# A change to a kernel

A Trainium2 kernel in raw Bass. Each change is traced through the code before it is run; then its result is given, and at the end why.

## The inputs

From the reference program:

~~~python
kernel_name = 'mk_recurrent_d2_jaxref_r8_09d4a2'
~~~

The reference program's inputs, by name, type and shape:

~~~text
L0_attn_x: float32 [1, 1024, 256]
L0_attn_wq: float32 [256, 16, 128]
L0_attn_wk: float32 [256, 16, 128]
L0_attn_wv: float32 [256, 16, 128]
L0_attn_wo: float32 [16, 128, 256]
L0_attn_q_scale: float32 [128]
L0_attn_k_scale: float32 [128]
L0_ffn_router_w: float32 [32, 256]
L0_ffn_e_bias: float32 [32]
L0_ffn_W_gate: float32 [32, 256, 128]
L0_ffn_W_up: float32 [32, 256, 128]
L0_ffn_W_down: float32 [32, 128, 256]
L0_ffn_shared_gate: float32 [256, 256]
L0_ffn_shared_up: float32 [256, 256]
L0_ffn_shared_down: float32 [256, 256]
L1_attn_Wq: float32 [256, 128]
L1_attn_Wk: float32 [256, 128]
L1_attn_Wkg1: float32 [256, 16]
L1_attn_Wkg2: float32 [16, 128]
L1_attn_bkg2: float32 [128]
L1_attn_Wv: float32 [256, 256]
L1_attn_Wg: float32 [256, 256]
L1_attn_bg: float32 [256]
L1_attn_Wo: float32 [256, 256]
L1_attn_ln1_w: float32 [256]
L1_attn_ln2_w: float32 [256]
L1_attn_W1: float32 [256, 704]
L1_attn_W3: float32 [256, 704]
L1_attn_W2: float32 [704, 256]
L1_ffn_router_w: float32 [256, 64]
L1_ffn_router_bias: float32 [64]
L1_ffn_wg: float32 [64, 256, 64]
L1_ffn_wu: float32 [64, 256, 64]
L1_ffn_wd: float32 [64, 64, 256]
L1_ffn_swg: float32 [2, 256, 256]
L1_ffn_swu: float32 [2, 256, 256]
L1_ffn_swd: float32 [2, 256, 256]
~~~

## The kernel

This version passes the check below. Parts that the changes do not touch are left out, as marked.

~~~python
import concourse.bass as bass
import numpy as np
from concourse import mybir
from contextlib import ExitStack
F32 = mybir.dt.float32
F16 = mybir.dt.float16
ALU = mybir.AluOpType
ACT = mybir.ActivationFunctionType
AX = mybir.AxisListType
P = 128
T = 1024
NT = T // P
D = 256
DC = D // P
HALF = 512
LN_EPS = 1e-5
H, HD = 16, 128
RMS_EPS0 = 1e-6
WSCALE = 64.0
E0, NG0, GE0, TKG0, K0, I0 = 32, 8, 4, 3, 4, 128
CAP = int(np.ceil(1.25 * T / E0))
# ... lines 22 to 25 left out
GH, GK, GV = 16, 8, 16
# ... lines 27 to 29 left out
E1, F1, K1 = 64, 64, 4
# ... lines 31 to 33 left out
class Chain:
    def __init__(self, engine, done):
        self.engine, self.done, self.count = engine, done, 0
    def __call__(self, instruction):
        self.count += 1
        instruction.then_inc(self.done, 1)
        self.engine.wait_ge(self.done, self.count)
# ... lines 41 to 45 left out
def identities(nc, env):
    ident, ident16 = env["sb"]("ident", [P, P], F32), env["sb"]("ident16", [P, P], F16)
    env.update(ident=ident, ident16=ident16)
    done = env["sem"]("ident_done")
    with nc.Block() as block:
        @block.gpsimd
        def _(pool):
            chain = Chain(pool, done)
            for m in (ident, ident16):
# ... lines 55 to 57 left out
def band(pool, chain, out, first, pattern, channel_multiplier, width):
    chain(pool.memset(out, 1.0))
    chain(pool.affine_select(out=out, in_=out, compare_op=ALU.is_ge, fill=0.0, base=first, pattern=pattern,
                             channel_multiplier=channel_multiplier))
    chain(pool.affine_select(out=out, in_=out, compare_op=ALU.is_ge, fill=0.0, base=width - 1 - first,
                             pattern=[[-step, n] for step, n in pattern], channel_multiplier=-channel_multiplier))
def mixture_masks(nc, env, sb):
    ones16 = sb("ones16", [P, P], F16)
    upper16 = sb("upper16", [P, P], F16)
    steps = sb("steps", [P, CAP], F32)
    slot_expert = sb("slot_expert", [P, ST, E0], F32)
    env.update(ones16=ones16, upper16=upper16, steps=steps, slot_expert=slot_expert)
    done = env["sem"]("masks_done")
    with nc.Block() as block:
        @block.gpsimd
        def _(pool):
# ... lines 74 to 77 left out
            chain(pool.iota(steps[:, :], [[1, CAP]], base=1, channel_multiplier=0,
                            allow_small_or_imprecise_dtypes=True))
            band(pool, chain, slot_expert[:, :, :], 0, [[P, ST], [-CAP, E0]], 1, CAP)
def head_masks(nc, env, sb):
    spread = sb("spread", [P, GK, P], F16)
    gather_h = sb("gather_h", [P, GK, P], F32)
    env.update(spread=spread, gather_h=gather_h)
    done = env["sem"]("head_masks_done")
    with nc.Block() as block:
        @block.gpsimd
        def _(pool):
# ... lines 89 to 95 stand in the diff
        mv = local.enter_context(nc.sbuf_tensor(tag + "_mv", [P, NT, 2], F32))
        var = local.enter_context(nc.sbuf_tensor(tag + "_var", [P, NT], F32))
        std = local.enter_context(nc.sbuf_tensor(tag + "_std", [P, NT], F32))
        inv = local.enter_context(nc.sbuf_tensor(tag + "_inv", [P, NT], F32))
        stats_done, mv_done, var_ready, std_ready = (sem(tag + s) for s in ("_st", "_mv", "_var", "_std"))
        inv_done, xn_ready, xT_ready, evac_done = (sem(tag + s) for s in ("_inv", "_xn", "_xT", "_ev"))
        with nc.Block() as block:
            @block.vector
            def _(dve):
# ... lines 105 to 116 left out
                for n in range(NT):
                    dve.tensor_scalar(xn[:, n, :], x[:, n, :], mv[:, n, 0:1], inv[:, n:n + 1],
                                      ALU.subtract, ALU.mult).then_inc(xn_ready, 1)
            @block.scalar
            def _(act):
                act.wait_ge(var_ready, 1)
                act.activation(std[:, :], var[:, :], ACT.Sqrt).then_inc(std_ready, 1)
                for n in range(NT):
                    act.wait_ge(xT_ready, n + 1)
                    act.activation(xnT[:, :, n * P:(n + 1) * P],
                                   psum[:, n % 2, 0:D].rearrange("p (c t) -> p c t", c=DC),
                                   ACT.Copy).then_inc(evac_done, 1)
            @block.tensor
            def _(pe):
                for n in range(NT):
                    pe.wait_ge(xn_ready, n + 1)
# ... lines 133 to 140 stand in the diff
    with nc.Block() as block:
        @block.vector
        def _(dve):
            for i, (x, high, low) in enumerate(pairs):
                dve.tensor_copy(high, x).then_inc(done, 1)
                dve.wait_ge(done, i + 1)
                dve.tensor_tensor(low, x, high, ALU.subtract)
def top_k_mask(dve, chain, scores, k, best, named, replaced, mask):
# ... lines 149 to 156 left out
def route0(nc, env, router_w, e_bias):
    sem, psum, ident = env["sem"], env["psum"], env["ident"]
    xnT, ones16, upper16, steps = env["xnT"], env["ones16"], env["upper16"], env["steps"]
    member, wk_h, wk_l = env["member"], env["wk_h"], env["wk_l"]
    with ExitStack() as local:
        def tmp(name, shape, dt=F32):
            return local.enter_context(nc.sbuf_tensor("r0_" + name, shape, dt))
        rw, rwT, bias = tmp("rw", [E0, D]), tmp("rwT", [P, DC, E0]), tmp("bias", [P, E0])
# ... lines 165 to 169 left out
        sel16 = tmp("sel16", [P, NT, E0], F16)
        w, wsum, winv = tmp("w", [P, NT, E0]), tmp("wsum", [P, NT]), tmp("winv", [P, NT])
        keep, place = tmp("keep", [P, NT, E0]), tmp("place", [P, NT, E0])
        loaded = [sem("r0_ld0"), sem("r0_ld1")]
# ... lines 174 to 178 left out
        with nc.Block() as block:
            @block.sync
            def _(sp):
                sp.dma_start(rw[:, :], router_w).then_inc(loaded[0], 16)
                sp.dma_start(bias[:, :], e_bias.partition_broadcast(P)).then_inc(loaded[1], 16)
            @block.tensor
            def _(pe):
                pe.wait_ge(loaded[0], 16)
                for c in range(DC):
                    last = pe.transpose(turned[:, c, :], rw[:, c * P:(c + 1) * P], ident[0:E0, 0:E0])
                last.then_inc(rwT_ready, 1)
                pe.wait_ge(rwT_done, 1)
                for n in range(NT):
                    for c in range(DC):
                        last = pe.matmul(logits[:, n, :], xnT[:, c, n * P:(n + 1) * P], rwT[:, c, :],
# ... lines 194 to 202 left out
            def _(act):
                act.wait_ge(rwT_ready, 1)
                act.activation(rwT[:, :, :], turned, ACT.Copy).then_inc(rwT_done, 1)
# ... lines 206 to 208 left out
            def _(dve):
                chain = Chain(dve, dve_done)
                dve.wait_ge(prob_ready, 1)
                dve.wait_ge(loaded[1], 16)
                chain(dve.tensor_tensor(sc[:, :, :], prob[:, :, :], bcast(bias[:, :], 1, NT), ALU.add))
                pair = sc[:, :, :].rearrange("p n (g a b) -> p (n g) a b", a=2, b=2)
                chain(dve.tensor_tensor(hi2[:, :, :], pair[:, :, :, 0], pair[:, :, :, 1], ALU.max))
                chain(dve.tensor_tensor(lo2[:, :, :], pair[:, :, :, 0], pair[:, :, :, 1], ALU.min))
# ... lines 217 to 240 left out
                chain(dve.tensor_tensor(wk_l[:, :, :], w[:, :, :], wk_h[:, :, :], ALU.subtract))
                for n in range(NT):
                    chain(dve.tensor_tensor(member[:, n, :, :], bcast(place[:, n, :], 2, CAP),
                                            bcast(steps[:, :], 1, E0), ALU.is_equal))
def experts0(nc, env, w_gate, w_up, w_down):
    sem, psum = env["sem"], env["psum"]
# ... lines 247 to 250 left out
    with ExitStack() as local:
        def tmp(name, shape, dt=F32):
            return local.enter_context(nc.sbuf_tensor("e0_" + name, shape, dt))
# ... lines 254 to 257 left out
        with nc.Block() as block:
            @block.tensor
            def _(pe):
                for c in range(DC):
                    for k, (at, size) in enumerate(cuts):
                        bank = c * len(cuts) + k
                        for n in range(NT):
                            slots = member[:, n, :, :].rearrange("p e c -> p (e c)")[:, at:at + size]
# ... lines 266 to 277 left out
            def _(act):
                for c in range(DC):
                    for k, (at, size) in enumerate(cuts):
                        bank = c * len(cuts) + k
                        act.wait_ge(gathered, bank + 1)
                        act.activation(xgT[:, c, at:at + size], psum[:, bank, 0:size], ACT.Copy).then_inc(xg_done, 1)
# ... lines 284 to 290 left out
        wd = [tmp(f"wd{b}", [P, D]) for b in range(2)]
# ... lines 292 to 296 left out
        gu_ready, silu_done, h_ready, y_ready, y_done = (sem("e0_" + s) for s in ("gu", "si", "h", "y", "yd"))
# ... lines 298 to 349 left out
def combine0(nc, env, shared_gate, shared_up, shared_down):
    sem, psum, ident = env["sem"], env["psum"], env["ident"]
    member, yT, w_slot, xnT, gate0 = (env[k] for k in ("member", "yT", "w_slot", "xnT", "gate0"))
    ident16 = env["ident16"]
    IC = IS // P
    with ExitStack() as local:
        def tmp(name, shape, dt=F32):
            return local.enter_context(nc.sbuf_tensor("c0_" + name, shape, dt))
# ... lines 358 to 361 left out
        loaded = [sem(f"c0_ld{i}") for i in range(3)]
        wT_ready, wT_done, gu_ready, silu_done, h_ready = (sem("c0_" + s) for s in ("wT", "wTd", "gu", "si", "h"))
# ... lines 364 to 408 left out
        y_ready, yh_done, yl_done, m_ready, m_done, o_ready, o_done = (
            sem("c1_" + s) for s in ("y", "yh", "yl", "m", "md", "o", "od"))
        mcuts = [(0, 8), (8, ST - 8)]
        with nc.Block() as block:
            @block.tensor
            def _(pe):
# ... lines 415 to 420 left out
                for n in range(NT):
                    slots = member[:, n, :, :].rearrange("p e c -> p (e c)")
                    for k, (at, size) in enumerate(mcuts):
                        step = 2 * n + k
# ... lines 425 to 467 left out
def mixture0(nc, env, w):
    with ExitStack() as local:
        def tmp(name, shape, dt=F32):
            return local.enter_context(nc.sbuf_tensor(name, shape, dt))
# ... lines 472 to 482 left out
def store_tokens(nc, env, tag, out, tile):
    stored = env["sem"](tag + "_stored")
# ... lines 485 to 489 left out
def attention0(nc, env, w):
    sem, psum, ident, ident16 = env["sem"], env["psum"], env["ident"], env["ident16"]
# ... lines 492 to 505 left out
    KT = NT
    PROB = 4096.0
    S_BANK, T_BANK, O_BANK, SIDE_BANKS = 0, 4, 6, (7, 6)
    with ExitStack() as local:
        def tmp(name, shape, dt=F32):
            return local.enter_context(nc.sbuf_tensor("a0_" + name, shape, dt))
        wf = [tmp(f"wf{b}", [P, DC, 3, HD]) for b in range(2)]
        w_h = [tmp(f"wh{b}", [P, DC, 3, HD], F16) for b in range(2)]
        w_l = [tmp(f"wl{b}", [P, DC, 3, HD], F16) for b in range(2)]
# ... lines 515 to 530 left out
        w_loaded = [sem(f"a0_wld{b}") for b in range(2)]
# ... lines 532 to 546 left out
        with nc.Block() as block:
# ... lines 548 to 562 left out
            def _(pool):
# ... lines 564 to 572 left out
                def split_weights(t, b, loads):
# ... lines 574 to 577 left out
                    flat, high = (x.rearrange("p c j d -> p (c j d)") for x in (wf[b][:, :, :, :], w_h[b][:, :, :, :]))
# ... lines 579 to 594 left out
                def split_parts(t, b):
                    later = not isinstance(t, int) or t >= 2
                    kinds = [(i, kind, g) for i, (kind, g) in enumerate(SIDE) if kind != "qk"]
                    for k, (i, kind, g) in enumerate(kinds):
                        pool.wait_ge(side_free, NS * t + i + 1)
                        if kind == "turn":
                            if g == 0 and later:
                                pool.wait_ge(s_ready, QT * (t - 1))
                            at = (slice(None), g // 2, slice((g % 2) * HALF, (g % 2 + 1) * HALF))
                            whole, high, low = qkT_f[at], qkT_h[b][at], qkT_l[b][at]
                        else:
                            if g == 0 and later:
                                pool.wait_ge(pv_ready, 2 * t - 2)
                            whole, high, low = (x[:, 4 * g:4 * g + 4, :].rearrange("p n d -> p (n d)")
# ... lines 609 to 624 left out
            def _(pe):
                def side(t, s, b):
# ... lines 627 to 638 left out
                    else:
# ... lines 640 to 643 left out
                        for k in range(tiles):
                            n = g * tiles + k
                            dst = out[:, k * cols:(k + 1) * cols]
                            for c in range(DC):
                                xh, xl = (x[:, c, n * P:(n + 1) * P] for x in (xT_h, xT_l))
                                wh, wl = (x[b][:, c, j0:j1, :].rearrange("p j d -> p (j d)") for x in (w_h, w_l))
# ... lines 650 to 722 left out
            def _(act):
                def side(t, s, b):
# ... lines 725 to 736 left out
                    elif kind == "turn":
                        j, at = g // 2, (g % 2) * HALF
                        if g == 0 and (later or t > 0):
                            act.wait_ge(qkT_ready, 4 * t)
                        act.activation(qkT_f[:, j, at:at + HALF], bank, ACT.Copy,
                                       scale=qk_scale[:, j:j + 1]).then_inc(side_free, 1)
                    else:
                        if g == 0 and (later or t > 0):
                            act.wait_ge(v_ready, 2 * t)
                        act.activation(v_f[:, 4 * g:4 * g + 4, :].rearrange("p n d -> p (n d)"), bank, ACT.Copy,
                                       scale=1.0 / WSCALE).then_inc(side_free, 1)
# ... lines 748 to 754 left out
                def turned(t, m):
# ... lines 756 to 759 left out
                    src = psum[:, T_BANK:T_BANK + 2, :].rearrange("p a (k q) -> p a k q", k=KT)
# ... lines 761 to 792 left out
            def _(dve):
# ... lines 794 to 819 left out
                def outputs(t, g):
                    dve.wait_ge(o_high, 2 * t + g + 1)
                    at = (slice(None), bass.ds(t, 1), slice(g * HALF, (g + 1) * HALF))
# ... lines 823 to 841 left out
def project0(nc, env, w):
    sem, psum = env["sem"], env["psum"]
    oT_h, oT_l, x, gate0 = (env[k] for k in ("oT_h", "oT_l", "x", "gate0"))
    with ExitStack() as local:
        def tmp(name, shape, dt=F32):
            return local.enter_context(nc.sbuf_tensor("p0_" + name, shape, dt))
        HQ = 4
        wf = [tmp(f"wf{b}", [P, HQ, D]) for b in range(2)]
        wo_h, wo_l = tmp("wo_h", [P, H, D], F16), tmp("wo_l", [P, H, D], F16)
        sg = [tmp(f"sg{b}", [P, D]) for b in range(2)]
        loaded = [sem(f"p0_ld{b}") for b in range(2)]
        wh_ready, w_ready, y_ready, sg_ready, x_ready = (sem("p0_" + s) for s in ("wh", "w", "y", "sg", "x"))
        wo = w["L0_attn_wo"].rearrange("h d e -> d h e")
        with nc.Block() as block:
# ... lines 856 to 862 left out
            def _(act):
                for q in range(H // HQ):
                    act.wait_ge(loaded[q % 2], 16 * (q // 2 + 1))
                    act.activation(wo_h[:, q * HQ:(q + 1) * HQ, :], wf[q % 2][:, :, :], ACT.Copy,
                                   scale=WSCALE).then_inc(wh_ready, 1)
# ... lines 868 to 894 left out
def gated_linear_attention(nc, env, w):
    sem, psum, ident = env["sem"], env["psum"], env["ident"]
    xn, s1 = env["xn"], env["s1"]
    KD = GH * GK
    G1 = 16
    FT = -(-HID // P)
    with ExitStack() as outer:
        def keep(name, shape, dt=F32):
            return outer.enter_context(nc.sbuf_tensor("g1_" + name, shape, dt))
# ... lines 904 to 910 left out
        def rms_turned(tag, source, which, xT):
            ss_done, ms_done, rt_done, inv_done, xr_ready, t_ready, evac = (
# ... lines 913 to 949 left out
        with ExitStack() as local:
            def tmp(name, shape, dt=F32):
                return local.enter_context(nc.sbuf_tensor("g1_" + name, shape, dt))
# ... lines 953 to 958 left out
            loads = [(wq, w["L1_attn_Wq"]), (wk, w["L1_attn_Wk"]), (wg1, w["L1_attn_Wkg1"]), (wv, w["L1_attn_Wv"]),
                     (wg, w["L1_attn_Wg"])]
            w_loaded = [sem(f"g1_wl{i}") for i in range(len(loads) + 3)]
# ... lines 962 to 976 left out
            q_ready, mid_ready, mid_done, z_ready, v_ready, g_ready = (sem("g1_" + s) for s in ("q", "m", "md", "z", "v", "g"))
# ... lines 978 to 1059 left out
            STEPS = 2 * GK
            with nc.Block() as block:
# ... lines 1062 to 1104 left out
                def _(act):
                    for cv in range(2):
                        act.wait_ge(o_step, 8 * (cv + 1))
                        act.activation(oT[:, cv, :], psum[:, 4 + 2 * cv:6 + 2 * cv, :].rearrange("p a b -> p (a b)"),
                                       ACT.Copy).then_inc(oT_done, 1)
            t_ready, o_done = sem("g3_t"), sem("g3_o")
            with nc.Block() as block:
                @block.tensor
                def _(pe):
                    for n in range(NT):
# ... lines 1115 to 1118 left out
                        last.then_inc(t_ready, 1)
                @block.scalar
                def _(act):
                    for n in range(NT):
                        act.wait_ge(t_ready, n + 1)
                        act.activation(o[:, n, :].rearrange("p (h c d) -> p c d h", c=2, d=8),
                                       psum[:, n % 2, 0:D].rearrange("p (c d h) -> p c d h", c=2, d=8), ACT.Copy).then_inc(o_done, 1)
        with ExitStack() as local:
            def tmp(name, shape, dt=F32):
                return local.enter_context(nc.sbuf_tensor("g4_" + name, shape, dt))
# ... lines 1129 to 1132 left out
            wo_loaded, dve_done, sq_done, rt_done, og_ready, t_ready, evac, y_ready, s_done = (
                sem("g4_" + s) for s in ("wl", "d", "sq", "rt", "og", "t", "e", "y", "s"))
            oh = o[:, :, :].rearrange("p n (h d) -> p (n h) d", h=GH)
            with nc.Block() as block:
# ... lines 1137 to 1140 left out
                def _(dve):
# ... lines 1142 to 1144 left out
                    chain(dve.tensor_tensor(oh, oh, bcast(mean[:, :], 2, GV), ALU.subtract))
# ... lines 1146 to 1152 left out
                    for n in range(NT):
                        dve.wait_ge(y_ready, n + 1)
                        dve.tensor_tensor(s1[:, n, :], psum[:, 2 + n % 2, 0:D], xn[:, n, :], ALU.add).then_inc(s_done, 1)
                @block.scalar
                def _(act):
# ... lines 1158 to 1161 left out
                    for n in range(NT):
                        act.wait_ge(t_ready, n + 1)
                        act.activation(ogT[:, :, n * P:(n + 1) * P], psum[:, n % 2, 0:D].rearrange("p (c t) -> p c t", c=DC),
                                       ACT.Copy).then_inc(evac, 1)
                @block.tensor
                def _(pe):
                    pe.wait_ge(og_ready, 1)
                    pe.wait_ge(wo_loaded, 16)
                    for n in range(NT):
                        if n >= 2:
                            pe.wait_ge(evac, n - 1)
                        for c in range(DC):
                            last = pe.transpose(psum[:, n % 2, c * P:(c + 1) * P], o[:, n, c * P:(c + 1) * P], ident[:, :])
                        last.then_inc(t_ready, 1)
                    for n in range(NT):
# ... lines 1177 to 1182 left out
                        last.then_inc(y_ready, 1)
        with ExitStack() as local:
            def tmp(name, shape, dt=F32):
                return local.enter_context(nc.sbuf_tensor("m1_" + name, shape, dt))
# ... lines 1187 to 1192 left out
            loaded = [sem(f"m1_l{i}") for i in range(4)]
            gu_ready, silu_done, h_ready, y_ready, y_done = (sem("m1_" + s) for s in ("gu", "si", "h", "y", "yd"))
            with nc.Block() as block:
                @block.sync
                def _(sp):
                    sp.dma_start(w1[:, :, :], w["L1_attn_W1"].rearrange("(c p) n -> p c n", p=P)).then_inc(loaded[0], 16)
                    sp.dma_start(w3[:, :, :], w["L1_attn_W3"].rearrange("(c p) n -> p c n", p=P)).then_inc(loaded[1], 16)
                    sp.dma_start(w2[:, 0:FT - 1, :], w["L1_attn_W2"][0:(FT - 1) * P, :].rearrange("(f p) n -> p f n", p=P)).then_inc(loaded[2], 16)
                    sp.dma_start(w2[0:REST, FT - 1, :], w["L1_attn_W2"][(FT - 1) * P:HID, :]).then_inc(loaded[3], 16)
                steps = [(f, half) for f in range(FT) for half in range(2)]
                @block.tensor
                def _(pe):
                    pe.wait_ge(loaded[0], 16)
                    pe.wait_ge(loaded[1], 16)
                    for s, (f, half) in enumerate(steps):
                        rows = min(P, HID - f * P)
                        if s >= 2:
                            pe.wait_ge(h_ready, s - 1)
# ... lines 1211 to 1214 left out
                        last.then_inc(gu_ready, 1)
                    pe.wait_ge(h_ready, len(steps))
                    pe.wait_ge(loaded[2], 16)
                    pe.wait_ge(loaded[3], 16)
                    for n in range(NT):
# ... lines 1220 to 1225 left out
                        last.then_inc(y_ready, 1)
                @block.scalar
                def _(act):
                    for s, (f, half) in enumerate(steps):
                        rows = min(P, HID - f * P)
                        act.wait_ge(gu_ready, s + 1)
                        if s >= 2:
                            act.wait_ge(h_ready, s - 1)
                        act.activation(sg[0:rows, s % 2, :], psum[0:rows, 2 * (s % 2), :], ACT.Silu).then_inc(silu_done, 1)
                @block.vector
                def _(dve):
                    for s, (f, half) in enumerate(steps):
                        rows = min(P, HID - f * P)
                        dve.wait_ge(silu_done, s + 1)
                        dve.tensor_tensor(hT[0:rows, f, half * HALF:(half + 1) * HALF], psum[0:rows, 2 * (s % 2) + 1, :],
                                          sg[0:rows, s % 2, :], ALU.mult).then_inc(h_ready, 1)
                    for n in range(NT):
                        dve.wait_ge(y_ready, n + 1)
                        dve.tensor_tensor(s1[:, n, :], s1[:, n, :], psum[:, 4 + n % 4, 0:D], ALU.add).then_inc(y_done, 1)
def route1(nc, env, router_w, router_bias, comb_dram):
    sem, psum, ident, xnT = env["sem"], env["psum"], env["ident"], env["xnT"]
    with ExitStack() as local:
        def tmp(name, shape, dt=F32):
            return local.enter_context(nc.sbuf_tensor("r1_" + name, shape, dt))
        rw, bias = tmp("rw", [P, DC, E1]), tmp("bias", [P, E1])
        es, er, sel = tmp("es", [P, NT, E1 + 8]), tmp("er", [P, NT, E1 + 8]), tmp("sel", [P, NT, E1])
        best, named = tmp("best", [P, NT, 8]), tmp("named", [P, NT, 8])
        shifted, prob, comb = tmp("shifted", [P, NT, E1]), tmp("prob", [P, NT, E1]), tmp("comb", [P, NT, E1])
        top, total = tmp("top", [P, NT]), tmp("total", [P, NT])
        combT = tmp("combT", [E1, T])
        loaded = [sem(f"r1_ld{i}") for i in range(2)]
        logits_ready, dve_done, exp_ready, comb_ready, t_ready, ct_ready, stored = (
            sem("r1_" + s) for s in ("lg", "d", "ex", "cb", "t", "ct", "st"))
        logits = psum[:, 0, :].rearrange("p (n e) -> p n e", n=NT)
# ... lines 1260 to 1266 stand in the diff
                sp.wait_ge(stored, 16)
            @block.tensor
            def _(pe):
                pe.wait_ge(loaded[0], 16)
                for n in range(NT):
                    for c in range(DC):
                        last = pe.matmul(logits[:, n, :], xnT[:, c, n * P:(n + 1) * P], rw[:, c, :],
# ... lines 1274 to 1276 left out
                for n in range(NT):
                    last = pe.transpose(psum[0:E1, 2 + n // 4, (n % 4) * P:(n % 4 + 1) * P], comb[:, n, :], ident[:, :])
                last.then_inc(t_ready, 1)
            @block.scalar
            def _(act):
                act.wait_ge(dve_done, 2)
                act.activation(prob[:, :, :], shifted[:, :, :], ACT.Exp).then_inc(exp_ready, 1)
                act.wait_ge(t_ready, 1)
                act.activation(combT[:, :], psum[0:E1, 2:4, :].rearrange("p a b -> p (a b)"), ACT.Copy).then_inc(ct_ready, 1)
            @block.vector
            def _(dve):
                chain = Chain(dve, dve_done)
                dve.wait_ge(logits_ready, 1)
                dve.wait_ge(loaded[1], 16)
                chain(dve.reduce_max(top[:, :], logits, AX.X))
                chain(dve.tensor_tensor(shifted[:, :, :], logits, bcast(top[:, :], 2, E1), ALU.subtract))
# ... lines 1293 to 1298 left out
                chain(dve.tensor_tensor(prob[:, :, :], prob[:, :, :], bcast(total[:, :], 2, E1), ALU.mult))
                chain(dve.tensor_tensor(prob[:, :, :], prob[:, :, :], sel[:, :, :], ALU.mult))
                chain(dve.reduce_sum(total[:, :], prob[:, :, :], AX.X))
                chain(dve.reciprocal(total[:, :], total[:, :]))
                dve.tensor_tensor(comb[:, :, :], prob[:, :, :], bcast(total[:, :], 2, E1), ALU.mult).then_inc(comb_ready, 1)
def mixture1(nc, env, w, out):
    sem, psum, ident = env["sem"], env["psum"], env["ident"]
# ... lines 1306 to 1312 stand in the diff
        def tmp(name, shape, dt=F32):
# ... lines 1314 to 1322 stand in the diff
        h_h = [tmp(f"hh{b}", [P, HALF], F16) for b in range(4)]
        h_l = [tmp(f"hl{b}", [P, HALF], F16) for b in range(4)]
# ... lines 1325 to 1420 stand in the diff
                        pe.wait_ge(g_ready, n - 1)
                    for c in range(DC):
                        last = pe.transpose(psum[:, 4 + n % 2, c * P:(c + 1) * P], yT[:, c, n * P:(n + 1) * P], ident[:, :])
# ... lines 1424 to 1438 stand in the diff
                    hs = 2 * s + half
                    act.wait_ge(h_ready, hs + 1)
# ... lines 1441 to 1463 stand in the diff
                        last = act.activation(yT[:, c, half * HALF:(half + 1) * HALF], psum[:, 2 * c + half, :], ACT.Copy,
                                              scale=1.0 / WSCALE)
                    last.then_inc(y_ready, 1)
                for n in range(NT):
                    act.wait_ge(t_ready, n + 1)
                    if n >= 2:
                        act.wait_ge(p_ready, n - 1)
                    act.activation(gate1[n % 2][:, :], psum[:, 4 + n % 2, 0:D], ACT.Silu).then_inc(g_ready, 1)
            @block.gpsimd
            def _(pool):
                with pool.Fori(0, PAIRS // 2) as i:
                    for b in range(2):
                        for half in range(2):
                            pool.wait_ge(silu_ready, 2 * (2 * i + b + 2) + half + 1)
                            if half == 0:
                                pool.wait_ge(cb_loaded[b], 32 * i + 32)
                            pool.tensor_tensor(sg[half][:, :], sg[half][:, :], cb[b][:, half * HALF:(half + 1) * HALF],
# ... lines 1481 to 1490 stand in the diff
                        dve.wait_ge(mixed, hs - 3)
                    else:
                        dve.wait_ge(silu_ready, hs + 1)
                    if not (isinstance(s, int) and s == 0):
                        dve.wait_ge(hl_ready, hs - 1)
                    dve.scalar_tensor_tensor(hf[half][:, :], psum[:, 5 + 2 * half, :], 1.0 / WSCALE, sg[half][:, :],
                                             ALU.mult, ALU.mult).then_inc(h_ready, 1)
                def low(s, b, half):
                    hs = 2 * s + half
# ... lines 1500 to 1514 stand in the diff
                    dve.wait_ge(p_ready, n + 1)
                    dve.tensor_tensor(x[:, n, :], x[:, n, :], prod[n % 2][:, :], ALU.add).then_inc(x_ready, 1)
    store_tokens(nc, env, "out", out, x)
def program(nc, w, out):
    with ExitStack() as ctx:
        def sb(name, shape, dt):
            return ctx.enter_context(nc.sbuf_tensor(name, shape, dt))
        in_use = []
        def sem(name):
            in_use.append(nc.alloc_semaphore(name=name))
            return in_use[-1]
        env = {"sem": sem, "sb": sb}
        env["psum"] = ctx.enter_context(nc.psum_tensor("psum", [P, 8, HALF], F32))
# ... lines 1528 to 1534 left out
        with ExitStack() as layer0:
            def tmp(name, shape, dt):
                return layer0.enter_context(nc.sbuf_tensor(name, shape, dt))
            env["gate0"] = tmp("gate0", [P, NT, D], F32)
            env["xT_h"], env["xT_l"] = tmp("xT_h", [P, DC, T], F16), tmp("xT_l", [P, DC, T], F16)
            with ExitStack() as norm:
                env["xn"] = norm.enter_context(nc.sbuf_tensor("xn0", [P, NT, D], F32))
                env["xnT"] = xnT = norm.enter_context(nc.sbuf_tensor("xnT0", [P, DC, T], F32))
                layer_norm(nc, env, "ln0", x, env["xn"], xnT)
                split16(nc, env, "xT0", [(xnT[:, :, :], env["xT_h"][:, :, :], env["xT_l"][:, :, :])])
                mixture0(nc, env, w)
            env["oT_h"], env["oT_l"] = tmp("oT_h", [P, H, T], F16), tmp("oT_l", [P, H, T], F16)
            attention0(nc, env, w)
            project0(nc, env, w)
        nc.clear_and_free_semaphores(in_use)
# ... lines 1550 to 1556 stand in the diff
    + ["L0_ffn_" + k for k in ("router_w", "e_bias", "W_gate", "W_up", "W_down", "shared_gate", "shared_up", "shared_down")] \
    + ["L1_attn_" + k for k in ("Wq", "Wk", "Wkg1", "Wkg2", "bkg2", "Wv", "Wg", "bg", "Wo", "ln1_w", "ln2_w", "W1", "W3", "W2")] \
    + ["L1_ffn_" + k for k in ("router_w", "router_bias", "wg", "wu", "wd", "swg", "swu", "swd")]
def kernel(**inputs):
    import concourse.bacc as bacc
    from concourse.bass_utils import run_bass_kernel_spmd
    nc = bacc.Bacc("TRN2", target_bir_lowering=False, num_devices=1)
    arrays, aps = {}, {}
# ... lines 1565 to 1572 left out
~~~

## The check

Each version is built for the chip and then run in the instruction-level simulator with its race detector on. The run must end, and the outputs must be finite and agree with the reference within bounds. A version can fail by a data race, a semaphore race, a deadlock, NaN or inf, wrong values, a read of memory that it has not written, or a refusal by the build. The simulator fills memory that was never written with NaN and refuses most reads of bytes that still belong to an earlier tile.

## Change 1, to the kernel above

~~~diff
--- before.py
+++ after.py
@@ -89,7 +89,7 @@
             chain = Chain(pool, done)
             band(pool, chain, spread[:, :, :], 0, [[GH * GK, GK], [1, P]], -GK, GK)
             band(pool, chain, gather_h[:, :, :], 0, [[GH * GK, GK], [-GK, P]], 1, GK)
-def layer_norm(nc, env, tag, x, xn, xnT):
+def layer_norm(nc, env, tag, x, xn, xnT, interleaved=False):
     sem, ident, psum = env["sem"], env["ident"], env["psum"]
     with ExitStack() as local:
         stats = local.enter_context(nc.sbuf_tensor(tag + "_stats", [P, NT, 6], F32))
@@ -133,8 +133,8 @@
                     if n >= 2:
                         pe.wait_ge(evac_done, n - 1)
                     for c in range(DC):
-                        last = pe.transpose(psum[:, n % 2, c * P:(c + 1) * P], xn[:, n, c * P:(c + 1) * P],
-                                            ident[:, :])
+                        channels = xn[:, n, c::DC] if interleaved else xn[:, n, c * P:(c + 1) * P]
+                        last = pe.transpose(psum[:, n % 2, c * P:(c + 1) * P], channels, ident[:, :])
                     last.then_inc(xT_ready, 1)
 def split16(nc, env, tag, pairs):
     done = env["sem"](tag + "_high")
@@ -1260,7 +1260,7 @@
         with nc.Block() as block:
             @block.sync
             def _(sp):
-                sp.dma_start(rw[:, :, :], router_w.rearrange("(c p) e -> p c e", p=P)).then_inc(loaded[0], 16)
+                sp.dma_start(rw[:, :, :], router_w.rearrange("(p c) e -> p c e", p=P)).then_inc(loaded[0], 16)
                 sp.dma_start(bias[:, :], router_bias.partition_broadcast(P)).then_inc(loaded[1], 16)
                 sp.wait_ge(ct_ready, 1)
                 sp.dma_start(comb_dram, combT[:, :]).then_inc(stored, 16)
@@ -1306,7 +1306,6 @@
     xnT, x, s1 = env["xnT"], env["x"], env["s1"]
     PAIRS = E1 // 2
     STEPS = PAIRS + SH1 // P
-    NW = 3 * DC
     comb_dram = nc.dram_tensor("comb_by_expert", [E1, T], F32, kind="Internal").ap()
     route1(nc, env, w["L1_ffn_router_w"], w["L1_ffn_router_bias"], comb_dram)
     with ExitStack() as local:
@@ -1314,9 +1313,12 @@
             return local.enter_context(nc.sbuf_tensor("e1_" + name, shape, dt))
         xT_h, xT_l = tmp("xTh", [P, DC, T], F16), tmp("xTl", [P, DC, T], F16)
         split16(nc, env, "e1_x", [(xnT[:, :, :], xT_h[:, :, :], xT_l[:, :, :])])
-        wf = [tmp(f"wf{b}", [P, NW, P]) for b in range(2)]
-        w_h = [tmp(f"wh{b}", [P, NW, P], F16) for b in range(2)]
-        w_l = [tmp(f"wl{b}", [P, NW, P], F16) for b in range(2)]
+        gu_f = [tmp(f"guf{b}", [P, 2, 2, DC, F1]) for b in range(2)]
+        gu_h = [tmp(f"guh{b}", [P, 2, DC, P], F16) for b in range(2)]
+        gu_l = [tmp(f"gul{b}", [P, 2, DC, P], F16) for b in range(2)]
+        dn_f = [tmp(f"dnf{b}", [P, DC, P]) for b in range(2)]
+        dn_h = [tmp(f"dnh{b}", [P, DC, P], F16) for b in range(2)]
+        dn_l = [tmp(f"dnl{b}", [P, DC, P], F16) for b in range(2)]
         cb = [tmp(f"cb{b}", [P, T]) for b in range(2)]
         sg = [tmp(f"sg{b}", [P, HALF]) for b in range(2)]
         hf = [tmp(f"hf{b}", [P, HALF]) for b in range(2)]
@@ -1325,96 +1327,108 @@
         yT = tmp("yT", [P, DC, T])
         gate1 = [tmp(f"gate{b}", [P, D]) for b in range(2)]
         prod = [tmp(f"prod{b}", [P, D]) for b in range(2)]
-        w_loaded = [sem(f"e1_wl{b}") for b in range(2)]
+        gu_loaded = [sem(f"e1_gl{b}") for b in range(2)]
+        dn_loaded = [sem(f"e1_dl{b}") for b in range(2)]
         cb_loaded = [sem(f"e1_cl{b}") for b in range(2)]
-        (wh_ready, w_ready, gu_ready, silu_ready, mixed, h_ready, hh_ready, hl_ready, down_done, y_ready,
-         t_ready, g_ready, p_ready, x_ready, stored) = (sem("e1_" + s) for s in (
-             "wh", "w", "gu", "si", "mi", "h", "hh", "hl", "dn", "y", "t", "g", "p", "x", "st"))
-        LOADS = 5 * 16
+        (guh_ready, gul_ready, dnh_ready, dnl_ready, gu_ready, silu_ready, mixed, h_ready, hh_ready, hl_ready,
+         down_done, y_ready, t_ready, g_ready, p_ready, x_ready) = (sem("e1_" + s) for s in (
+             "gh", "gl", "dh", "dl", "gu", "si", "mi", "h", "hh", "hl", "dn", "y", "t", "g", "p", "x"))
+        GU_LOADS = 2 * 16
         wg, wu, wd = (w["L1_ffn_" + k] for k in ("wg", "wu", "wd"))
         swg, swu, swd = (w["L1_ffn_" + k] for k in ("swg", "swu", "swd"))
-        def steps(engine, step):
-            for s in range(2):
-                step(s, s, False)
-            with engine.Fori(0, PAIRS // 2) as i:
-                for b in range(2):
-                    step(2 * i + 2 + b, b, True)
-            for s in range(STEPS - 2, STEPS):
-                step(s, s % 2, False)
         with nc.Block() as block:
             @block.sync
             def _(sp):
-                def load_shared(q, b):
+                def load_shared_gate_up(q, b):
                     e, at = q // 2, (q % 2) * P
                     for j, src in enumerate((swg, swu)):
-                        for c in range(DC):
-                            sp.dma_start(wf[b][:, DC * j + c, :], src[e, c * P:(c + 1) * P, at:at + P]).then_inc(w_loaded[b], 16)
-                    sp.dma_start(wf[b][:, 2 * DC:, :].rearrange("p c d -> p (c d)"), swd[e, at:at + P, :]).then_inc(w_loaded[b], 16)
-                def load_routed(pair, b):
+                        sp.dma_start(gu_f[b][:, j, :, :, :].rearrange("p e c f -> p (e c f)").rearrange("p (c f) -> p c f", c=DC),
+                                     src[e, :, at:at + P].rearrange("(p c) f -> p c f", p=P)).then_inc(gu_loaded[b], 16)
+                def load_shared_down(q, b):
+                    e, at = q // 2, (q % 2) * P
+                    sp.dma_start(dn_f[b][:, :, :].rearrange("p c d -> p (c d)"), swd[e, at:at + P, :]).then_inc(dn_loaded[b], 16)
+                def load_gate_up(pair, b):
                     for j, src in enumerate((wg, wu)):
-                        for c in range(DC):
-                            sp.dma_start(wf[b][:, DC * j + c, :].rearrange("p (e f) -> p e f", e=2),
-                                         src[bass.ds(2 * pair, 2), c * P:(c + 1) * P, :].rearrange("e p f -> p e f"))\
-                              .then_inc(w_loaded[b], 16)
-                    sp.dma_start(wf[b][:, 2 * DC:, :].rearrange("p c d -> p (c d)"),
-                                 wd[bass.ds(2 * pair, 2), :, :].rearrange("e f d -> (e f) d")).then_inc(w_loaded[b], 16)
+                        sp.dma_start(gu_f[b][:, j, :, :, :].rearrange("p e c f -> p e (c f)"),
+                                     src[bass.ds(2 * pair, 2), :, :].rearrange("e (p c) f -> p e (c f)", p=P))\
+                          .then_inc(gu_loaded[b], 16)
+                def load_down(pair, b):
+                    sp.dma_start(dn_f[b][:, :, :].rearrange("p c d -> p (c d)"),
+                                 wd[bass.ds(2 * pair, 2), :, :].rearrange("e f d -> (e f) d")).then_inc(dn_loaded[b], 16)
                 def load_comb(pair, b):
                     for e in range(2):
                         sp.dma_start(cb[b][e * F1:(e + 1) * F1, :],
                                      comb_dram[bass.ds(2 * pair + e, 1), :].rearrange("o t -> (o t)").partition_broadcast(F1))\
                           .then_inc(cb_loaded[b], 16)
                 for b in range(2):
-                    load_shared(b, b)
+                    load_shared_gate_up(b, b)
+                    load_shared_down(b, b)
+                for b in range(2):
                     load_comb(b, b)
                 for b in range(2):
-                    sp.wait_ge(w_ready, b + 1)
-                    load_routed(b, b)
+                    sp.wait_ge(gul_ready, b + 1)
+                    load_gate_up(b, b)
+                    sp.wait_ge(dnl_ready, b + 1)
+                    load_down(b, b)
                 with sp.Fori(0, PAIRS // 2 - 1) as i:
                     for b in range(2):
-                        sp.wait_ge(w_ready, 2 * i + b + 3)
-                        load_routed(2 * i + b + 2, b)
                         sp.wait_ge(mixed, 2 * (2 * i + b) + 2)
                         load_comb(2 * i + b + 2, b)
+                        sp.wait_ge(gul_ready, 2 * i + b + 3)
+                        load_gate_up(2 * i + b + 2, b)
+                        sp.wait_ge(dnl_ready, 2 * i + b + 3)
+                        load_down(2 * i + b + 2, b)
                 for b in range(2):
-                    sp.wait_ge(w_ready, PAIRS + b + 1)
-                    load_shared(2 + b, b)
+                    sp.wait_ge(gul_ready, PAIRS + b + 1)
+                    load_shared_gate_up(2 + b, b)
+                    sp.wait_ge(dnl_ready, PAIRS + b + 1)
+                    load_shared_down(2 + b, b)
             @block.tensor
             def _(pe):
                 def gate_up(s, b, half):
                     hs = 2 * s + half
                     if half == 0:
-                        pe.wait_ge(w_ready, s + 1)
-                    if not (isinstance(s, int) and hs < 2):
+                        pe.wait_ge(gul_ready, s + 1)
+                    if not (isinstance(s, int) and s == 0):
                         pe.wait_ge(h_ready, hs - 1)
                     cols = slice(half * HALF, (half + 1) * HALF)
                     for j in range(2):
                         out = psum[:, 4 + 2 * half + j, :]
                         for c in range(DC):
-                            wh, wl = w_h[b][:, DC * j + c, :], w_l[b][:, DC * j + c, :]
+                            wh, wl = gu_h[b][:, j, c, :], gu_l[b][:, j, c, :]
                             pe.matmul(out, wh, xT_h[:, c, cols], start=(c == 0), stop=False)
                             pe.matmul(out, wh, xT_l[:, c, cols], start=False, stop=False)
                             last = pe.matmul(out, wl, xT_h[:, c, cols], start=False, stop=(c == DC - 1))
                     last.then_inc(gu_ready, 1)
                 def down(s, b, half, first=False, end=False):
                     hs = 2 * s + half
+                    if half == 0:
+                        pe.wait_ge(dnl_ready, s + 1)
                     pe.wait_ge(hl_ready, hs + 1)
                     hh, hl = h_h[2 * b + half][:, :], h_l[2 * b + half][:, :]
                     for c in range(DC):
                         out = psum[:, 2 * c + half, :]
-                        wh, wl = w_h[b][:, 2 * DC + c, :], w_l[b][:, 2 * DC + c, :]
+                        wh, wl = dn_h[b][:, c, :], dn_l[b][:, c, :]
                         pe.matmul(out, wh, hh, start=first, stop=False)
                         pe.matmul(out, wh, hl, start=False, stop=False)
                         last = pe.matmul(out, wl, hh, start=False, stop=end)
                     last.then_inc(down_done, 1)
-                def step(s, b, routed):
-                    first = isinstance(s, int) and s == 0
+                gate_up(0, 0, 0)
+                gate_up(0, 0, 1)
+                for half in range(2):
+                    gate_up(1, 1, half)
+                    down(0, 0, half, first=True)
+                with pe.Fori(0, PAIRS // 2) as i:
+                    for b in range(2):
+                        for half in range(2):
+                            gate_up(2 * i + 2 + b, b, half)
+                            down(2 * i + 1 + b, 1 - b, half)
+                for s in range(STEPS - 2, STEPS):
                     for half in range(2):
-                        gate_up(s, b, half)
-                        if not first:
-                            down(s - 1, 1 - b, half, isinstance(s, int) and s == 1)
-                steps(pe, step)
+                        gate_up(s, s % 2, half)
+                        down(s - 1, (s - 1) % 2, half)
                 for half in range(2):
-                    down(STEPS - 1, (STEPS - 1) % 2, half, False, True)
+                    down(STEPS - 1, (STEPS - 1) % 2, half, end=True)
                 for n in range(NT):
                     pe.wait_ge(y_ready, n // 4 + 1)
                     if n >= 2:
@@ -1424,15 +1438,27 @@
                     last.then_inc(t_ready, 1)
             @block.scalar
             def _(act):
-                def split_high(s, b, loads):
-                    act.wait_ge(w_loaded[b], LOADS * loads)
+                def gate_up_high(s, b, loads, routed):
+                    act.wait_ge(gu_loaded[b], GU_LOADS * loads)
+                    if not (isinstance(s, int) and s < 2):
+                        act.wait_ge(gu_ready, 2 * s - 2)
+                    if routed:
+                        for j in range(2):
+                            last = act.activation(gu_h[b][:, j, :, :].rearrange("p c (e f) -> p e c f", e=2), gu_f[b][:, j, :, :, :],
+                                                  ACT.Copy, scale=WSCALE)
+                    else:
+                        last = act.activation(gu_h[b][:, :, :, :].rearrange("p j c n -> p (j c n)"),
+                                              gu_f[b][:, :, :, :, :].rearrange("p j e c f -> p (j e c f)"), ACT.Copy, scale=WSCALE)
+                    last.then_inc(guh_ready, 1)
+                def down_high(s, b, loads):
+                    act.wait_ge(dn_loaded[b], 16 * loads)
                     if not (isinstance(s, int) and s < 2):
                         act.wait_ge(down_done, 2 * s - 2)
-                    act.activation(w_h[b][:, :, :], wf[b][:, :, :], ACT.Copy, scale=WSCALE).then_inc(wh_ready, 1)
-                def silu(s, b, half, routed):
+                    act.activation(dn_h[b][:, :, :], dn_f[b][:, :, :], ACT.Copy, scale=WSCALE).then_inc(dnh_ready, 1)
+                def silu(s, b, half):
                     hs = 2 * s + half
                     act.wait_ge(gu_ready, hs + 1)
-                    if not (isinstance(s, int) and hs < 2):
+                    if not (isinstance(s, int) and s == 0):
                         act.wait_ge(h_ready, hs - 1)
                     act.activation(sg[half][:, :], psum[:, 4 + 2 * half, :], ACT.Silu, scale=1.0 / WSCALE).then_inc(silu_ready, 1)
                 def high(s, b, half):
@@ -1441,23 +1467,28 @@
                     if not (isinstance(s, int) and s < 2):
                         act.wait_ge(down_done, hs - 3)
                     act.activation(h_h[2 * b + half][:, :], hf[half][:, :], ACT.Copy).then_inc(hh_ready, 1)
-                split_high(0, 0, 1)
-                split_high(1, 1, 1)
-                for s in range(2):
-                    for half in range(2):
-                        silu(s, s, half, False)
-                        high(s, s, half)
-                    split_high(s + 2, s, 2)
-                with act.Fori(0, PAIRS // 2) as i:
-                    for b in range(2):
-                        for half in range(2):
-                            silu(2 * i + 2 + b, b, half, True)
-                            high(2 * i + 2 + b, b, half)
-                        split_high(2 * i + 4 + b, b, i + 3)
-                for s in range(STEPS - 2, STEPS):
-                    for half in range(2):
-                        silu(s, s % 2, half, False)
-                        high(s, s % 2, half)
+                def step(s, b, gate_up=None, down=None):
+                    silu(s, b, 0)
+                    high(s, b, 0)
+                    silu(s, b, 1)
+                    if gate_up is not None:
+                        gate_up_high(s + 2, b, *gate_up)
+                    high(s, b, 1)
+                    if down is not None:
+                        down_high(s + 1, 1 - b, down)
+                gate_up_high(0, 0, 1, False)
+                down_high(0, 0, 1)
+                gate_up_high(1, 1, 1, False)
+                step(0, 0, (2, True), 1)
+                step(1, 1, (2, True), 2)
+                with act.Fori(0, PAIRS // 2 - 1) as i:
+                    step(2 * i + 2, 0, (i + 3, True), i + 2)
+                    step(2 * i + 3, 1, (i + 3, True), i + 3)
+                LAST = PAIRS // 2 + 2
+                step(STEPS - 4, 0, (LAST, False), LAST - 1)
+                step(STEPS - 3, 1, (LAST, False), LAST)
+                step(STEPS - 2, 0, None, LAST)
+                step(STEPS - 1, 1)
                 act.wait_ge(down_done, 2 * STEPS)
                 for half in range(2):
                     for c in range(DC):
@@ -1481,10 +1512,24 @@
                                                ALU.mult).then_inc(mixed, 1)
             @block.vector
             def _(dve):
-                def split_low(s, b):
-                    dve.wait_ge(wh_ready, s + 1)
-                    dve.scalar_tensor_tensor(w_l[b][:, :, :], wf[b][:, :, :], WSCALE, w_h[b][:, :, :],
-                                             ALU.mult, ALU.subtract).then_inc(w_ready, 1)
+                def gate_up_low(s, b, routed):
+                    dve.wait_ge(guh_ready, s + 1)
+                    if routed:
+                        by_expert = "p (e f) -> p e f"
+                        for j in range(2):
+                            for c in range(DC):
+                                last = dve.scalar_tensor_tensor(
+                                    gu_l[b][:, j, c, :].rearrange(by_expert, e=2), gu_f[b][:, j, :, c, :], WSCALE,
+                                    gu_h[b][:, j, c, :].rearrange(by_expert, e=2), ALU.mult, ALU.subtract)
+                    else:
+                        last = dve.scalar_tensor_tensor(gu_l[b][:, :, :, :].rearrange("p j c n -> p (j c n)"),
+                                                        gu_f[b][:, :, :, :, :].rearrange("p j e c f -> p (j e c f)"), WSCALE,
+                                                        gu_h[b][:, :, :, :].rearrange("p j c n -> p (j c n)"), ALU.mult, ALU.subtract)
+                    last.then_inc(gul_ready, 1)
+                def down_low(s, b):
+                    dve.wait_ge(dnh_ready, s + 1)
+                    dve.scalar_tensor_tensor(dn_l[b][:, :, :], dn_f[b][:, :, :], WSCALE, dn_h[b][:, :, :],
+                                             ALU.mult, ALU.subtract).then_inc(dnl_ready, 1)
                 def hidden(s, b, half, routed):
                     hs = 2 * s + half
                     if routed:
@@ -1500,15 +1545,27 @@
                     dve.wait_ge(hh_ready, hs + 1)
                     dve.tensor_tensor(h_l[2 * b + half][:, :], hf[half][:, :], h_h[2 * b + half][:, :],
                                       ALU.subtract).then_inc(hl_ready, 1)
-                split_low(0, 0)
-                split_low(1, 1)
-                def step(s, b, routed):
-                    for half in range(2):
-                        hidden(s, b, half, routed)
-                        low(s, b, half)
-                    if not isinstance(s, int) or s < STEPS - 2:
-                        split_low(s + 2, b)
-                steps(dve, step)
+                def step(s, b, routed, gate_up=None, down=True):
+                    hidden(s, b, 0, routed)
+                    low(s, b, 0)
+                    if gate_up is not None:
+                        gate_up_low(s + 2, b, gate_up)
+                    hidden(s, b, 1, routed)
+                    low(s, b, 1)
+                    if down is not None:
+                        down_low(s + 1, 1 - b)
+                gate_up_low(0, 0, False)
+                down_low(0, 0)
+                gate_up_low(1, 1, False)
+                step(0, 0, False, True)
+                step(1, 1, False, True)
+                with dve.Fori(0, PAIRS // 2 - 1) as i:
+                    step(2 * i + 2, 0, True, True)
+                    step(2 * i + 3, 1, True, True)
+                step(STEPS - 4, 0, True, False)
+                step(STEPS - 3, 1, True, False)
+                step(STEPS - 2, 0, False)
+                step(STEPS - 1, 1, False, down=False)
                 for n in range(NT):
                     dve.wait_ge(g_ready, n + 1)
                     dve.tensor_tensor(prod[n % 2][:, :], gate1[n % 2][:, :], s1[:, n, :], ALU.mult).then_inc(p_ready, 1)
@@ -1550,7 +1607,7 @@
         nc.all_engine_barrier()
         env["xn"], env["xnT"] = sb("xn1", [P, NT, D], F32), sb("xnT1", [P, DC, T], F32)
         env["s1"] = sb("s1", [P, NT, D], F32)
-        layer_norm(nc, env, "ln1", x, env["xn"], env["xnT"])
+        layer_norm(nc, env, "ln1", x, env["xn"], env["xnT"], interleaved=True)
         gated_linear_attention(nc, env, w)
         mixture1(nc, env, w, out)
 _INS = ["L0_attn_x"] + ["L0_attn_" + k for k in ("wq", "wk", "wv", "wo", "q_scale", "k_scale")] \
~~~

### Trace

1. Hunks in order.
 - `layer_norm`: gains `interleaved`; transpose input becomes `xn[:, n, c::DC]`. PSUM banks 0/1 as before.
 - `route1`: `rw` loaded with "(p c) e".
 - `mixture1` buffers: `wf/w_h/w_l` become `gu_f/gu_h/gu_l` and `dn_f/dn_h/dn_l`.
 - Semaphores: `gu_loaded`, `dn_loaded`, `guh_ready`, `gul_ready`, `dnh_ready`, `dnl_ready` replace `w_loaded`, `wh_ready`, `w_ready`; the e1 `stored` goes.
 - SP: loads split in two, waits regrouped. PE: `down` waits on `dnl_ready`; loops unrolled by hand.
 - ACT and DVE: splits divided, new `step` functions with optional arguments.
 - `program`: ln1 called with `interleaved=True`.

2. Interleaving. `c::DC` over D=256 gives 128 columns, so `xnT[p,c,t]` holds channel 2p+c. `rw` under "(p c) e" puts channel 2p+c at [p,c]. Gate and up use "(p c) f", the same mapping. Does gated attention read the turned `xnT`? Its printed head takes only `xn, s1`, and `rms_turned` receives its own `xT`; part of that body is left out. Every printed contraction agrees. `dn` contracts over hidden units, and its output channels stay natural.

3. Shapes. `gu_f[b][:, j]` is 2·2·64 = 256 columns. Routed loads fill it as e,c,f, with (c f) contiguous in DRAM. Shared loads regroup it as c (2) by 128, and the flat copies into `gu_h` as "j c n" match that. The routed ACT copy writes "p e c f" into p c (e f), input dims e,c,f: equal shapes. DVE handles each c with [e,f] on both sides. Bytes per pair: 4096+2048 = 6144 fp32, the old 2·6·128·4. Space is unchanged.

4. SP load counts. Each `gu_loaded[b]` group is two DMAs of 16, i.e. `GU_LOADS` = 32; `dn_loaded` is 16. Can the next group's increments satisfy an earlier wait? The next group issues only after `gul_ready`, which follows ACT's wait for the current one. As the Trainium skill says, a DMA count is safe only at the full value without another DMA in flight on that semaphore; that holds here.

5. ACT load indices should be s//2+1. Step 0: `gate_up_high(2,0,2)`, `down_high(1,1,1)`. Step 1: (3,1,2), `down_high(2,0,2)`. Loop i=7: step 16 gives gate_up 18 with 10, down 17 with 9; step 17 gives gate_up 19 with 10, down 18 with 10. Last i=14: gate_up 32 and 33 with 17, down 31 with 16, down 32 with 17. The load calls cover four shared halves (q 0..3) around 32 routed pairs, so STEPS is 36, although `SH1`'s line is left out. LAST=18: gate_up 34, 35 with 18; down 33 with 17, 34 with 18, 35 with 18. All match.

6. Buffer reuse. `gu_h[b]` for step s is rewritten after `gu_ready` 2s-2, i.e. both halves of gate_up through s-2. `gu_l` follows through `guh_ready`. `dn_h` waits `down_done` 2s-2, covering down s-2; `dn_l` follows through `dnh_ready`. `gu_f` and `dn_f` are overwritten after `gul_ready`/`dnl_ready`, which come after both readers. Banks 4 to 7 keep the `h_ready` hs-1 wait; for ints `s == 0` equals the old `hs < 2`.

7. Several instructions with one `last.then_inc`: in routed `gate_up_high` two activations, in `gate_up_low` four DVE operations. ScalarE and VectorE queues are strict FIFO, and a next VectorE operation held by the pipe flush starts after the previous one; the outputs are disjoint. On these lines the last increment covers the group.

8. Circular waits at the start. SP b=1 waits `dnl_ready` 2, from `down_low(1)` at the end of DVE step 0. That step needs `gate_up_high(2)`, whose pair 0 load was already issued for b=0. Closed.

9. A middle trip: SP at pair p waits `mixed` 2p+2. That needs silu of step p+2, so ACT has passed `gate_up_high(p+3)` and `down_high(p+2)`. Those need gate/up pair p+1 and down pair p, both already loaded. The tail waits 33+b on both semaphores; `dnl_ready` 34 lies after `gate_up_high(34)`, whose load was issued with b=0.

10. PE: gate_up runs 0, 1, then 2..33, then 34, 35; down runs 0, then 1..32, then 33, 34, then 35 with `end=True`. `down(s)` needs `dnl_ready` s+1, made at the end of step s-1 on DVE. ACT's `down_high(s+1)` needs down(s-1), which PE issues right after gate_up(s) halves. No cycle.

11. DVE calls against ACT counts. `gate_up_low`: 0, 1, then 2..33 routed (step 1 gives 3, loop reaches 33), 34 and 35 unrouted; ACT matches with 36 increments of `guh_ready`. `down_low`: the initial call 0, then one per `step`, `down_low(s + 1, 1 - b)`.

12. How does the last DVE step suppress it? The call is `step(STEPS - 1, 1, False, down=False)`, while the test is `if down is not None:` and the default is `down=True`. `False is not None` is true. So `down_low(36, 0)` is emitted, starting with `dve.wait_ge(dnh_ready, 37)`.

13. Who brings `dnh_ready` to 37? Only ACT's `down_high`: one initial call, 1 and 2 from steps 0 and 1, 3..32 from 15 loop trips of two, then 33, 34, 35. That is 36 increments. ACT's final `step(STEPS - 1, 1)` leaves `down=None`, and its own test then skips. Nothing else increments it.

14. Consequence. DVE has finished `low(35,1)`, so PE can finish down 35, ACT writes yT, and PE and ACT go on through gate tiles. ACT then needs `p_ready` n-1 from n=2, which DVE never gives because it stands before the `prod` loop. `x_ready` never comes and the block never ends. The wait is unconditional, outside any `Fori`, so every schedule meets it.

15. Forecast: the printed reuse and load counts show no earlier race or wrong layout. The certain fault is VectorE waiting for a 37th `dnh_ready` increment when only 36 exist; the run should hang there.

Verdict before the run: it deadlocks (chance of passing: 3 in 100).

### Result

The version deadlocked.

~~~text
DeadlockException: Deadlock detected!
simulate(): machine quiescent with 22 timeline(s) still parked — deadlock:
  core 0 I-6693: parked on SemWait { wait: SyncWait { sync_type: semaphore, id: 202, ant_name: Some("e1_g"), wait_mode: sem_ge_imm, wait_value: Some(3), wait_reg: None }, receive_overhead_ns: 29 }
  core 0 I-6917: parked on SemWait { wait: SyncWait { sync_type: semaphore, id: 203, ant_name: Some("e1_p"), wait_mode: sem_ge_imm, wait_value: Some(1), wait_reg: None }, receive_overhead_ns: 8 }
  core 0 I-7142: parked on SemWait { wait: SyncWait { sync_type: semaphore, id: 191, ant_name: Some("e1_dh"), wait_mode: sem_ge_imm, wait_value: Some(37), wait_reg: None }, receive_overhead_ns: 7 }
[cut]
~~~

## Trying a fix

Steps 12 to 14 found this fault. The third parked line, `e1_dh` at 37, is VectorE in the surplus `down_low(36, 0)`; `e1_p` at 1 is ScalarE at tile 2, and `e1_g` at 3 is TensorE at tile 4. The listing is cut there. The last VectorE call must pass `None`.

~~~diff
--- before.py
+++ after.py
@@ -1566,5 +1566,5 @@
                 step(STEPS - 3, 1, True, False)
                 step(STEPS - 2, 0, False)
-                step(STEPS - 1, 1, False, down=False)
+                step(STEPS - 1, 1, False, down=None)
                 for n in range(NT):
                     dve.wait_ge(g_ready, n + 1)
~~~

With `down=None` the test skips the call, so VectorE makes 36 down splits, 0 to 35, matching ScalarE's 36 increments, and goes on to the `prod` loop. The `gate_up=False` calls must stay: there `False` selects the unrouted layout. No count, buffer or wait is added. What remains is whatever the hang hid: the gate and store tail, or wrong values from the interleaved channels, whose printed mappings agree. Chance of passing: 88 in 100.

The patched version passed the check.

The run confirms that 36 down splits suffice, and that the loads, channel layout and gate tail hold together; none was tested alone, and the patched version was not run on a chip. The patch cures the fault and gives up nothing. "The last VectorE call must pass `None`" is too strong: testing `if down:` in that `step` would serve too, since all other calls leave `down` at `True`.

## Why change 1 failed

The rule comes from the code: a wait above the total of increments that its semaphore can receive never ends. Before the change, the test `s < STEPS - 2` skipped the split beyond the last step. A chip would hang too, since the Trainium skill's hang page names unsatisfiable semaphore waits as a cause; that is not run.

The trace in hindsight. The forecast was right. Steps 12 to 14 decided it: they evaluated the guard, recounted the increments as 1+2+30+3, and predicted where ScalarE would stand, as the message shows.

Step 2 rested partly on the left-out body of `rms_turned`, and step 5 inferred `STEPS` 36 without the line of `SH1`. The wait value, `STEPS` + 1, settles the second, and the pass of the patched version settles the layout for the check. Step 4 puts its rule too tightly: the two DMAs of one `gu_loaded` group are in flight together on that semaphore, and the wait is safe because `GU_LOADS` counts both and the next group is issued only after `gul_ready`, which follows the wait.

To carry over. When a change gives a helper optional arguments, evaluate its guard for each value the calls really pass, `False` against `is not None` included, then compare the highest wait with the total of increments on that semaphore.
